# A change to a kernel

A Trainium2 kernel in raw Bass. Each change is traced through the code before it is run; then its result is given, and at the end why.

## The inputs

From the reference program:

~~~python
kernel_name = 'mk_seq_postln_d2_jaxref_r8_99eb1a'
~~~

The reference program's inputs, by name, type and shape:

~~~text
L0_attn_x: float32 [2, 1024, 128]
L0_attn_Wq: float32 [512, 128]
L0_attn_Wk: float32 [512, 128]
L0_attn_Wv: float32 [1024, 128]
L0_attn_Wg: float32 [1024, 128]
L0_attn_Wo: float32 [128, 1024]
L0_attn_gn_weight: float32 [1024]
L0_attn_gn_bias: float32 [1024]
L0_ffn_norm1_w: float32 [128]
L0_ffn_norm2_w: float32 [128]
L0_ffn_Wq: float32 [128, 128]
L0_ffn_Wdkv: float32 [64, 128]
L0_ffn_Wuk: float32 [128, 64]
L0_ffn_Wuv: float32 [128, 64]
L0_ffn_Wo: float32 [128, 128]
L0_ffn_ln_g: float32 [64]
L0_ffn_ln_b: float32 [64]
L0_ffn_gate_w: float32 [4, 128]
L0_ffn_gate_b: float32 [4]
L0_ffn_W1: float32 [4, 512, 128]
L0_ffn_b1: float32 [4, 512]
L0_ffn_W2: float32 [4, 128, 512]
L0_ffn_b2: float32 [4, 128]
L1_attn_Wq: float32 [128, 128]
L1_attn_bq: float32 [128]
L1_attn_Wk: float32 [128, 128]
L1_attn_bk: float32 [128]
L1_attn_Wv: float32 [128, 128]
L1_attn_bv: float32 [128]
L1_attn_Wo: float32 [128, 128]
L1_ffn_weight: float32 [128, 128]
~~~

## The kernel

This version passes the check below. Parts that the changes do not touch are left out, as marked.

~~~python
from contextlib import ExitStack
from itertools import accumulate
import concourse.bass as bass
from concourse import mybir
import numpy as np
F32 = mybir.dt.float32
BF16 = mybir.dt.bfloat16
I32 = mybir.dt.int32
U32 = mybir.dt.uint32
ALU = mybir.AluOpType
ACT = mybir.ActivationFunctionType
AX = mybir.AxisListType
P = 128
B, T = 2, 1024
NT = T // P
NTILE = B * NT
RH, RD, RV = 8, 64, 128
AH, AD = 16, 8
HG = 4
NG = AH // HG
NS = 3
VROWS, VW = 32, AD + 1
KV = 64
NE, HID = 4, 512
EM = HID // P
PARTS = 3
HALF = 64
Q_OF, K_OF = (0, 0, 0, 1, 1, 1, 2), (0, 1, 2, 0, 1, 2, 0)
NPROD = len(Q_OF)
SROWS = NPROD * AD
MROWS = SROWS + PARTS
EROWS = MROWS + 2
RSQRT_SEED = float(0x5F3759DF)
MASKED = -1e30
NEG = -1e9
QSCALE = AD ** -0.5
C = 512
QT = C // P
MAXIMA = HG * QT
O_LAG, N_LAG, Y_LAG = 2, 4, 6
SORTED = NT + NE - 1
W1S = 4
PROBS = 3
def as_bf16(a):
    u = np.ascontiguousarray(a, dtype=np.float32).view(np.uint32)
    half = ((u + 0x7FFF + ((u >> 16) & 1)) >> 16).astype(np.uint16)
    return np.ascontiguousarray(half).view(np.float32)
def constants():
# ... lines 49 to 77 left out
    c["c_kcos"] = np.tile(cos8, (AH, 1)).astype(f)
    c["c_ksin"] = np.tile(sin8, (AH, 1)).astype(f)
# ... lines 80 to 106 left out
def swap_halves(w):
    return w.reshape(AH, 2, AD // 2, -1)[:, ::-1].reshape(AH * AD, -1)
# ... lines 109 to 144 left out
    def __init__(self, tensor, words):
        self.tensor, self.words, self.at, self.most = tensor, words, 0, 0
    def tile(self, *shape, dtype=F32, rows=P):
        n = int(np.prod(shape))
        words = n if dtype != BF16 else (n + 1) // 2
        a = self.tensor[0:rows, self.at:self.at + words]
        self.at += words
        self.most = max(self.most, self.at)
        assert self.at <= self.words, (self.at, self.words)
        if dtype != F32:
            a = a.bitcast(dtype)
        if len(shape) == 1:
            return a
        names = " ".join("abcde"[:len(shape)])
        sizes = {k: s for k, s in zip("abcde", shape)}
        return a.rearrange(f"p ({names}) -> p {names}", **sizes)
def build(nc, d, out, phases=5):
    ctx = ExitStack()
    with ctx:
        words = 52000
        A = Arena(ctx.enter_context(nc.sbuf_tensor("arena", [P, words], F32)), words)
        PS = ctx.enter_context(nc.psum_tensor("banks", [P, 8, 512], F32))
        def sem(name):
            return ctx.enter_context(nc.semaphore(name))
        def bank(b):
            return PS[:, b, :]
        def pair(q):
            return PS[:, 2 * q:2 * q + 2, :].rearrange("p b n -> p (b n)")
        q_dram = nc.dram_tensor("q_products", [2, B, P, NPROD, T], BF16, kind="Internal").ap()
        k_dram = nc.dram_tensor("k_products", [2, B, P, NPROD, T], BF16, kind="Internal").ap()
        xs_dram = [nc.dram_tensor(f"sorted_rows_{b}", [SORTED * P, P + 1], F32, kind="Internal").ap() for b in range(B)]
        ys_dram = [nc.dram_tensor(f"expert_rows_{b}", [T + SORTED * P, P], F32, kind="Internal").ap() for b in range(B)]
        X = A.tile(NTILE, P)
        ident = A.tile(P)
        masks = A.tile(12, P, dtype=BF16)
        identb = masks[:, 9, :]
        stats = A.tile(NTILE, 6)
        mv = A.tile(NTILE, 2)
        newt = A.tile(2, 16)
        rstd = A.tile(16)
        epst = A.tile(2)
        sq = A.tile(P)
        xss, xrr, shift = A.tile(NTILE), A.tile(NTILE), A.tile(NTILE)
        U = A.tile(NTILE, P)
        common_end = A.at
        wqk, wv, wg = A.tile(2 * RH * RD), A.tile(RH * RV), A.tile(RH * RV)
        wo = A.tile(RH, P)
        gn = A.tile(2, RH)
        decay, gchunk = A.tile(RH * P), A.tile(4 * P)
        rcos, rsin = A.tile(NT, RD // 2), A.tile(NT, RD // 2)
        gq, gk = A.tile(RH), A.tile(RH)
        stacks_at = A.at
        XT = A.tile(NTILE, P)
        rc, rs = A.tile(2 * RH * RD), A.tile(2 * RH * RD)
        rot = [A.tile(2 * RH * RD) for _ in range(2)]
        outputs_at = A.at
        qd = [A.tile(RH * RD) for _ in range(2)]
        kd = [A.tile(RH * RD) for _ in range(2)]
        qkT = A.tile(8, P)
        vv = [A.tile(RH, P) for _ in range(2)]
        sm = A.tile(RH, P)
        state = [A.tile(4 * P) for _ in range(2)]
        stdec = A.tile(4 * P)
        oc = [A.tile(RH, P) for _ in range(2)]
        wmean, gvar, grs, gnt = A.tile(RH), A.tile(RH), A.tile(RH), A.tile(2, RH)
        osq = A.tile(RH, P)
        on = A.tile(RH, P)
        sig = A.tile(RH, P)
        ga = A.tile(RH, P)
        uu = A.tile(RH, P)
        retention_end = A.at
        V = A.tile(B, NT, AH, VW)
        mx = [A.tile(2, MAXIMA) for _ in range(2)]
        nm1, nm2 = A.tile(P, rows=MAXIMA), A.tile(P, rows=MAXIMA)
        nmp = [A.tile(PARTS, P, dtype=BF16, rows=MAXIMA) for _ in range(2)]
        pick_at = A.at
        kq = [[A.tile(C) for _ in range(2)] for _ in range(2)]
        hn_at = A.at
        rem = [[A.tile(C) for _ in range(2)] for _ in range(2)]
        parts = [[A.tile(PARTS, C, dtype=BF16) for _ in range(2)] for _ in range(2)]
        lst, lmv = A.tile(QT, 6), [A.tile(QT, 2) for _ in range(2)]
        lvar, lrs, ltmp = ([A.tile(QT) for _ in range(2)] for _ in range(3))
        latent_at = A.at
        wq2, wuk2 = A.tile(2, P), A.tile(2, P, rows=KV)
        wdkv, wuv = A.tile(KV), A.tile(P, rows=KV)
        norms, lnp = A.tile(2), A.tile(2, rows=KV)
        latent_end = A.at
        wout, token, bqs = A.tile(P), A.tile(NT), A.tile(1)
        table_at = A.at
        tab_cos, tab_sin = A.tile(T), A.tile(T)
        group_at = A.at
        hn_, hT = [A.tile(QT, P) for _ in range(2)], [A.tile(C) for _ in range(2)]
        lat, latT = [A.tile(QT, KV) for _ in range(2)], [A.tile(C, rows=KV) for _ in range(2)]
        raw = [[A.tile(C) for _ in range(2)] for _ in range(2)]
        group_end = A.at
        A.at = common_end
        Pr = [A.tile(HG, C) for _ in range(PROBS)]
        assert A.at <= stacks_at
        A.at = stacks_at
        slots = [(A.tile(2, 2, C, dtype=BF16), A.tile(2, T, dtype=BF16)) for _ in range(NS)]
        Qs, Ks = zip(*slots[1:], slots[0])
        assert A.at <= outputs_at
        A.at = outputs_at
        tw, twp, twn = A.tile(P), A.tile(P), A.tile(P)
        tsum, tsc, thalf = A.tile(1), A.tile(1), A.tile(1)
        ones = A.tile(P)
        t_xT = A.tile(NTILE, P)
        osb = A.tile(2, 512)
        rden = A.tile(NT // 2, HG)
        On = A.tile(NT, P)
        OT = A.tile(T)
        h2T, yg = A.tile(T), A.tile(NT, P)
        b2, w2 = A.tile(NE * P), A.tile(NE * EM, P)
        assert A.at <= retention_end
        A.at = table_at
        w1 = [A.tile(HID) for _ in range(W1S)]
        assert A.at <= group_at
        A.at = group_at
        xs, hsT, hid = A.tile(SORTED, P + 1), A.tile(SORTED * P), [A.tile(HID) for _ in range(2)]
        hn = A.tile(NT, P + 1)
        assert A.at <= group_end
        A.at = latent_at
        wqkv, bqk, bv = A.tile(3, P), A.tile(2), A.tile(P)
        gate, enorm = A.tile(NE), A.tile(2)
        assert A.at <= latent_end
        A.at = pick_at
        b1, gateb, steps = A.tile(NE * EM), A.tile(NE), A.tile(NT + SORTED + 1)
        logit, hot, top, left = A.tile(NT, NE), A.tile(NT, NE), A.tile(NT), A.tile(NT)
        hotb = A.tile(NT + 1, NE, dtype=BF16)
        rank, over, need, start = A.tile(NT, NE), A.tile(NE, NT), A.tile(NE), A.tile(NE)
        slot_f, slot_i = A.tile(NT), A.tile(NT, dtype=U32)
        past, whose = A.tile(SORTED + 1, NE - 1), A.tile(SORTED + 1)
        A.at += -A.at % 4
        whose_i = A.tile(2, SORTED + 1, dtype=I32)
        b1_of, pick1 = A.tile(SORTED + 1, EM), A.tile(SORTED + 1, EM)
# ... lines 280 to 306 left out
        PART_DMAS = (3, 3)
# ... lines 308 to 310 left out
        def chain(eng, s):
            def link(ins):
                counts[s.name] = counts.get(s.name, 0) + 1
                ins.then_inc(s, 1)
                eng.wait_ge(s, counts[s.name])
            return link
        def rsqrt(eng, link, y, v, tmp):
            link(eng.tensor_scalar(y.bitcast(I32), v.bitcast(I32), -0.5, RSQRT_SEED, ALU.mult, ALU.add))
            for k in range(3):
                link(eng.scalar_tensor_tensor(out=tmp, in0=y, scalar=-0.5, in1=y, op0=ALU.mult, op1=ALU.mult))
                link(eng.tensor_tensor(tmp, tmp, v, ALU.mult))
                ins = eng.scalar_tensor_tensor(out=y, in0=tmp, scalar=1.5, in1=y, op0=ALU.add, op1=ALU.mult)
                if k < 2:
                    link(ins)
            return ins
        def root_of(eng, link, y, v, tmp):
            link(eng.tensor_tensor(y, v, epst[:, 1:2].to_broadcast(list(v.shape)), ALU.pow))
            link(eng.tensor_tensor(tmp, y, y, ALU.mult))
            link(eng.tensor_tensor(tmp, tmp, v, ALU.mult))
            link(eng.tensor_scalar(tmp, tmp, -0.5, 1.5, ALU.mult, ALU.add))
            return eng.tensor_tensor(y, y, tmp, ALU.mult)
        def heads(a, n=RH):
            return a.rearrange("p (h v) -> p h v", h=n)
        def spread(a, n, w):
            return a.unsqueeze(2).to_broadcast([P, n, w])
        def statistics(v_, link, lo, hi):
            for i in range(lo, hi):
                ins = v_.bn_stats(stats[:, i, :], X[:, i, :])
            link(ins)
            for i in range(lo, hi):
                ins = v_.bn_aggr(mv[:, i, :], stats[:, i, :])
            link(ins)
        def parted(eng, kind, m):
            if m >= 0:
                eng.wait_ge(pj[kind], m + 1)
        def ready(e, s, n):
            if n >= 1:
                e.wait_ge(s, n)
        def stored_wait(eng, w, i):
            if i >= 2:
                eng.wait_ge(part_stored[w][i % 2], 16 * PART_DMAS[w] * (i // 2))
        def first_of(m):
            return NT - 1 + QT * m
        USES = {(first_of(m) + i // 2, i % 2): (kind, m) for m in range(2)
                for i, kind in enumerate("T A Q S L K KS V".split())}
        USE = {at: i for i, at in enumerate(sorted(USES))}
        def norm1_rooted(link, m):
            g_ = nc.gpsimd
            t = slice(QT * m, QT * (m + 1))
            link(g_.tensor_tensor(xss[:, t], newt[:, 1, t], newt[:, 1, t], ALU.mult))
            link(g_.tensor_tensor(xss[:, t], xss[:, t], mv[:, t, 1], ALU.mult))
            link(g_.tensor_scalar(xss[:, t], xss[:, t], 1e-6, None, ALU.add))
            return root_of(g_, link, xrr[:, t], xss[:, t], newt[:, 0, t])
        def norm1_scaled(m):
            for i in range(QT * m, QT * (m + 1)):
                ins = nc.vector.tensor_scalar(X[:, i, :], X[:, i, :], mv[:, i, 0:1], newt[:, 1, i:i + 1],
                                              ALU.subtract, ALU.mult)
            return ins
        def norm1_made(m):
            for i in range(QT * m, QT * (m + 1)):
                ins = nc.scalar.activation(hn_[m % 2][:, i % QT, :], X[:, i, :], ACT.Copy, scale=xrr[:, i:i + 1])
            return ins
        def latents_rooted(link, m):
            g_, c = nc.gpsimd, m % 2
            link(g_.tensor_scalar(lvar[c], lmv[c][:, :, 1], 1e-5, None, ALU.add))
            return root_of(g_, link, lrs[c], lvar[c], ltmp[c])
        def rotated(link, w, m):
            g_ = nc.gpsimd
            cols = slice(m % 2 * C, (m % 2 + 1) * C)
            link(g_.tensor_tensor(raw[w][0], raw[w][0], tab_cos[:, cols], ALU.mult))
            link(g_.tensor_tensor(raw[w][1], raw[w][1], tab_sin[:, cols], ALU.mult))
            return g_.tensor_tensor(kq[w][m % 2], raw[w][0], raw[w][1], ALU.add)
        def latents_statted(link, m):
            v_, c = nc.vector, m % 2
            for t in range(QT):
                ins = v_.bn_stats(lst[:, t, :], lat[c][:, t, :])
            link(ins)
            for t in range(QT):
                ins = v_.bn_aggr(lmv[c][:, t, :], lst[:, t, :])
            return ins
        def latents_scaled(m):
            c = m % 2
            for t in range(QT):
                ins = nc.vector.tensor_scalar(lat[c][:, t, :], lat[c][:, t, :], lmv[c][:, t, 0:1], lrs[c][:, t:t + 1],
                                              ALU.subtract, ALU.mult)
            return ins
        def gate_product(pe, i):
            for s in range(RH):
                ins = nc.tensor.matmul(bank(s // 4)[:, (s % 4) * P:(s % 4 + 1) * P],
                                       wg[:, s * P:(s + 1) * P], XT[:, i, :], start=True, stop=True)
            ins.then_inc(g_done, 1)
        def project_out(pe, i):
            pe.wait_ge(u_ready, i + 1)
            ready(pe, y_added, i)
            ready(pe, use_emptied, sum(at <= (i + 2, 1) for at in USES))
            for s in range(RH):
                ins = nc.tensor.matmul(bank(7)[:, 0:P], uu[:, s, :], wo[:, s, :],
                                       start=(s == 0), stop=(s == RH - 1))
            ins.then_inc(y_done, 1)
        def turn_normed(pe, i):
            pe.wait_ge(o_normed, i + 1)
            pe.wait_ge(sc_masked, min(i + 2, NTILE))
            for s in range(RH):
                ins = nc.tensor.transpose(bank(4 + s // 4)[:, (s % 4) * P:(s % 4 + 1) * P], on[:, s, :], ident)
            ins.then_inc(onT_done, 1)
        def keep_output(act, i):
            act.wait_ge(o_done, i + 1)
            ready(act, o_normed, i - 1)
            nc.scalar.activation(oc[i % 2].rearrange("p s t -> p (s t)"), pair(1), ACT.Copy).then_inc(o_kept, 1)
            act.wait_ge(o_kept, i + 1)
            ready(act, var_summed, i)
            nc.scalar.activation(osq, oc[i % 2], ACT.Square).then_inc(o_squared, 1)
        def affine(act, i):
            act.wait_ge(onT_done, i + 1)
            ready(act, u_ready, i)
            for s in range(RH):
                ins = nc.scalar.activation(ga[:, s, :], bank(4 + s // 4)[:, (s % 4) * P:(s % 4 + 1) * P],
                                           ACT.Identity, scale=gn[:, 0, s:s + 1], bias=gn[:, 1, s:s + 1])
            ins.then_inc(onT_affine, 1)
        def open_gate(act, i):
            act.wait_ge(g_done, i + 1)
            ready(act, u_ready, i)
            nc.scalar.activation(sig.rearrange("p s t -> p (s t)"), pair(0), ACT.Silu).then_inc(g_silu, 1)
        def sum_squares(dve, i):
            dve.wait_ge(o_squared, i + 1)
            ready(dve, o_rstd, i)
            nc.vector.tensor_reduce(gvar, osq, AX.X, ALU.add).then_inc(var_summed, 1)
        def gated(dve, i):
            dve.wait_ge(onT_affine, i + 1)
            dve.wait_ge(g_silu, i + 1)
            ready(dve, y_done, i)
            nc.vector.tensor_tensor(uu, ga, sig, ALU.mult).then_inc(u_ready, 1)
        def normalise(dve, i):
            dve.wait_ge(o_rstd, i + 1)
            ready(dve, onT_done, i)
            nc.vector.tensor_tensor(on, oc[i % 2], spread(grs, RH, P), ALU.mult).then_inc(o_normed, 1)
        def add_output(dve, link, i):
            v_ = nc.vector
            dve.wait_ge(y_done, i + 1)
            v_.tensor_tensor(X[:, i, :], bank(7)[:, 0:P], X[:, i, :], ALU.add).then_inc(y_added, 1)
            dve.wait_ge(y_added, i + 1)
            link(v_.bn_stats(stats[:, i, :], X[:, i, :]))
            link(v_.bn_aggr(mv[:, i, :], stats[:, i, :]))
        def group_root(pool, link, i):
            g_ = nc.gpsimd
            pool.wait_ge(var_summed, i + 1)
            link(g_.tensor_scalar(gvar, gvar, 1.0 / RV, 1e-5, ALU.mult, ALU.add))
            ready(pool, o_normed, i)
            root_of(g_, link, grs, gvar, gnt[:, 0, :]).then_inc(o_rstd, 1)
        def part0(w, m):
            return nc.scalar.activation(parts[w][m % 2][:, 0, :], kq[w][m % 2], ACT.Copy)
        def remainder(e_, w, m):
            return e_.tensor_tensor(rem[w][m % 2], kq[w][m % 2], parts[w][m % 2][:, 0, :], ALU.subtract)
        def part1(w, m):
            return nc.scalar.activation(parts[w][m % 2][:, 1, :], rem[w][m % 2], ACT.Copy)
        def part2(e_, w, m):
            return e_.tensor_tensor(parts[w][m % 2][:, 2, :], rem[w][m % 2], parts[w][m % 2][:, 1, :], ALU.subtract)
# ... lines 468 to 495 left out
            def turn_x(q):
                for k in range(4):
                    i = 4 * q + k
                    ins = nc.tensor.transpose(bank(2 + q)[:, k * P:(k + 1) * P], X[:, i, :], ident)
                ins.then_inc(xT_done, 1)
# ... lines 501 to 518 left out
                    ins = nc.tensor.matmul(bk, wq2[:, "QS".index(kind), :], hT[c], start=True, stop=True)
# ... lines 520 to 524 left out
                    ins = nc.tensor.matmul(bk, wuk2[:, ("K", "KS").index(kind), :], latT[c], start=True, stop=True)
# ... lines 526 to 530 left out
            def project_qk(n):
                for c in range(2):
                    ins = nc.tensor.matmul(bank(c), XT[:, n, :], wqk[:, c * 512:(c + 1) * 512], start=True, stop=True)
                ins.then_inc(qk_done, 1)
            def idle(n):
                for _ in range(n):
                    nc.tensor.matmul(bank(7)[:, 0:P], uu[:, 0, :], uu[:, 1, :], start=True, stop=True)
# ... lines 538 to 760 left out
        def _(act):
            s_ = nc.scalar
            link = chain(act, act_step)
            for q in range(4):
                act.wait_ge(xT_done, q + 1)
                s_.activation(XT[:, 4 * q:4 * q + 4, :], bank(2 + q).rearrange("p (k t) -> p k t", k=4),
                              ACT.Copy).then_inc(xT_copied, 1)
            def empty_bank7(n, slot):
                if (n, slot) not in USES:
# ... lines 770 to 792 left out
            for n in range(NTILE):
                if n >= 1:
                    keep_output(act, n - 1)
                if n < NTILE:
                    act.wait_ge(qkT_done, n + 1)
                    ready(act, o_done, n)
                    s_.activation(qkT.rearrange("p s t -> p (s t)"), pair(3), ACT.Copy).then_inc(qkT_copied, 1)
                if n >= 2:
                    affine(act, n - 2)
                if n < NTILE:
                    act.wait_ge(v_done, n + 1)
                    ready(act, o_done, n - 1)
                    s_.activation(vv[n % 2].rearrange("p s t -> p (s t)"), pair(1), ACT.Copy).then_inc(v_copied, 1)
                empty_bank7(n, 0)
                for m in range(2):
# ... lines 808 to 834 left out
        t_shift, t_late = sem("t_shift"), sem("t_late")
        u_squared, x2_ready = sem("u_squared"), sem("x2_ready")
        stack = [sem(f"stack_loaded_{k}") for k in range(NS)]
        stack_late = [sem(f"late_queries_loaded_{k}") for k in range(NS)]
        mrow = [sem(f"max_rows_loaded_{k}") for k in range(2)]
        ones_loaded = [sem(f"ones_loaded_{k}") for k in range(NS)]
        ring_full, ring_dve, ring_act = sem("ring_full"), sem("ring_used_by_dve"), sem("ring_used_by_act")
        score_done, exp_done, av_done = sem("score_done"), sem("exp_done"), sem("av_done")
        o_copied, mx_ready, m_split = sem("o_copied"), sem("mx_ready"), sem("m_split")
        e_picked, e_placed, e_steered, e_biased = (sem("e_" + k) for k in ("picked", "placed", "steered", "biased"))
        GROUPS = [range(4 * g, min(4 * g + 4, SORTED)) for g in range((SORTED + 3) // 4)]
        e_sorted = [sem(f"e_sorted_{b}") for b in range(B)]
        xs_loaded = [[sem(f"sorted_loaded_{b}_{g}") for g in range(len(GROUPS))] for b in range(B)]
        ys_put = [sem(f"expert_rows_put_{b}") for b in range(B)]
        ys_back = [sem(f"expert_rows_back_{h}") for h in range(2)]
        x_summed, x_statted, x_rooted, x1_ready = (sem("x_" + k) for k in ("summed", "statted", "rooted", "scaled"))
        BLOCKS = 2 * B * NG
        MS = 2 * BLOCKS
        RING = (2, 0)
        S_BANK, SCORES, AV_BANK = 4, 3, 7
        STACK_DMAS, LATE_DMAS = 4, 2
        LOAD_AT = {7: (0, 3), 10: (1, 4), 11: (9, 12)}
        LEADS, AHEAD = (12, 12), 8
        def tiles(m):
            return QT if m < BLOCKS and m % 2 == 0 else NT
        def first_unit(m):
            return sum(tiles(k) for k in range(m))
        us = [(m, j) for m in range(MS) for j in range(tiles(m))]
        NU = len(us)
        CROSS = first_unit(BLOCKS)
        def maxima_of(m, j):
            c = m % 2
            if m < BLOCKS:
                return (QT * (c + 1) - 1 - j % QT, c if j // QT == c else 0)
            return QT * c + j // 2, j % 2
        def queries(m, kt):
            c = m % 2
            return (c * C if m >= BLOCKS else max(kt * P, c * C)), (c + 1) * C
        def narrow(m, kt):
            lo, hi = queries(m, kt)
            return hi - lo <= C // 2
        def narrow_scan(m, j):
            qt, kc = maxima_of(m, j)
            return m < BLOCKS and kc == m % 2 and qt % QT < QT // 2
        score_use, exps_of = {}, []
        for s, (m, kt) in enumerate(us):
# ... lines 881 to 885 left out
        def scanned(u):
            if u < AHEAD:
                return u - AHEAD
            if u < 2 * LEADS[0] - AHEAD:
                return (u - AHEAD) // 2
            if u < CROSS:
                return u - LEADS[0]
            if u < CROSS + NT:
                return CROSS - 7 + (u - CROSS) // 2
            return max(u - LEADS[1], CROSS - 7 + NT // 2)
# ... lines 896 to 929 left out
        def order():
            after, midst, scans = {}, {}, {}
            for u in range(NU):
                scans.setdefault(scanned(u), []).append(u)
            for m in range(MS):
                end = first_unit(m + 1)
                if m == 1:
                    midst[scanned(end - 1) + 1] = [("M", m), ("split", m)]
                else:
                    after.setdefault(scanned(end - 1) + 1, []).extend([("M", m), ("split", m)])
                if m == MS - 1:
                    continue
                o_lag, n_lag, y_lag = (0, 1, 2) if m == MS - 2 else (O_LAG, N_LAG, Y_LAG)
                after.setdefault(end + 1 + o_lag, []).append(("O", m))
                if m // 2 % NG == NG - 1:
                    bc = (m // 2 // NG, m % 2)
                    after.setdefault(end + 1 + n_lag, []).append(("N", bc))
                    after.setdefault(end + 1 + y_lag, []).append(("Y", bc))
            for step, e in batch1_projections():
                after.setdefault(step, []).append(e)
            for b in range(B):
                for step, e in experts_of(b):
                    after.setdefault(step, []).append(e)
            for step, e in ((-13, ("ones", 0)), (-12, ("L", 0)), (-11, ("L", 1)), (-11, ("Ls", 0)), (-10, ("W", 0)), (-9, ("Ls", 1)), (-9, ("T", 0)),
                            (-8, ("T", 1)), (-8, ("P", 0)), (-8, ("R", 0)), (-7, ("P", 1)), (-6, ("R", 1)), (-5, ("Rs", 0)),
                            (-4, ("L", 2)), (-4, ("Rs", 1)), (-2, ("Ls", 2)), (-1, ("Ta", 2)), (-1, ("P", 2)), (-1, ("R", 2))):
                after.setdefault(NU + step, []).append(e)
            assert max(map(len, scans.values())) <= HG // 2
            seq = []
            for s in range(min(after), NU + 1):
                pairs = [("A", (u, x)) for u in scans.get(s, []) for x in range(1 if narrow_scan(*us[u]) else 2)]
                for x in range(2):
                    if (s, x) in score_use:
                        seq.append(("S", (s, x)))
                    seq += pairs[(x * len(pairs) + 1) // 2:((x + 1) * len(pairs) + 1) // 2]
                    if -6 <= s < 0:
                        seq.append(("warm", 2))
                    if 0 < s <= NU:
                        seq.append(("V", (s - 1, x)))
                    if x == 0:
                        seq += midst.get(s, [])
                seq += sorted(after.get(s, []), key=lambda e: (e[0] != "put") + (e[0] == "split"))
            last = (2 * B - 1, 1)
            return seq + [("O", MS - 1), ("N", last), ("Rs", 2), ("Y", last), ("L", 3), ("Ta", 3), ("P", 3), ("R", 3)]
        RINGED = "A M O N Y W T Ta P H G C x h y D k q v T0 Q QS lat KL K KS V0".split()
        BY_ACT, BY_BOTH = "M H x k q Ta T0 Q QS lat KL K KS V0".split(), "h"
        ring = [e for e in order() if e[0] in RINGED]
        place = {e: r for r, e in enumerate(ring)}
        by_dve = list(accumulate(int(e[0] not in BY_ACT) for e in ring))
        by_act = list(accumulate(int(e[0] in BY_ACT or e[0] in BY_BOTH) for e in ring))
        def emptied(eng, r):
            if ring[r][0] not in BY_ACT:
                eng.wait_ge(ring_dve, by_dve[r])
            if ring[r][0] in BY_ACT or ring[r][0] in BY_BOTH:
                eng.wait_ge(ring_act, by_act[r])
        def taken(eng, kind, k):
            emptied(eng, place[kind, k])
        def scored(m):
            return HG * first_unit(m + 1)
        def rows_of(b, i):
            return slice(i * P, (i + 1) * P)
        def attention():
            def ring_bank(r):
                return RING[r % len(RING)]
            @block.sync
            def _(sp):
                def store_parts(l, b):
                    for c in range(2):
# ... lines 998 to 1001 left out
                        for i in range(2):
                            sp.dma_start(q_dram[l, b, :, 3 * i:3 * i + 3, cols],
                                         q[:, i:i + 1, :].to_broadcast([P, 3, C])).then_inc(part_stored[0][c], 16)
                        sp.dma_start(q_dram[l, b, :, 6:7, cols], q[:, 2:3, :]).then_inc(part_stored[0][c], 16)
                        sp.wait_ge(pj["k_part2"], item + 1)
# ... lines 1007 to 1012 left out
                def load_stack(n, part):
# ... lines 1014 to 1016 left out
                    if n > 1:
                        at = LOAD_AT.get(n, (0, 8) if l else (4, 7))
                        sp.wait_ge(score_done, HG * max(first_unit(2 * (n - 2)) + at[part], 1))
                    for r in range(2):
                        rows, odd = slice(HALF * r, HALF * r + SROWS), slice(g * HG + r, (g + 1) * HG, 2)
# ... lines 1022 to 1032 left out
                def load_picks_of(b):
                    sp.dma_start(gateb, d["e_gateb"].to_broadcast([P, NE])).then_inc(load_picks, 16)
                    sp.dma_start(steps, d["c_steps"].to_broadcast([P, NT + SORTED + 1])).then_inc(load_picks, 16)
                    sp.dma_start(b1, d["e_b1"]).then_inc(load_picks, 16)
                def load_sorted(b):
                    sp.wait_ge(e_sorted[b], 16 * NT)
                    if b:
                        sp.wait_ge(ys_put[b - 1], 16 * SORTED)
                    rows = xs_dram[b].rearrange("(i p) o -> p i o", p=P)
                    for g, tiles_ in enumerate(GROUPS):
                        t = slice(tiles_[0], tiles_[-1] + 1)
                        sp.dma_start(xs[:, t, :], rows[:, t, :]).then_inc(xs_loaded[b][g], 16)
                def load_steer(b):
                    sp.wait_ge(e_steered, b + 1)
                    _, values = nc.values_load_multi_w_load_instructions(
                        whose_i[0:1, 0, :], (mybir.EngineType.SP,), min_val=0, max_val=(NE - 1) * HID,
                        skip_runtime_bounds_check_because="a count of at most 3 of 3 comparisons, times 512")
                    return values
                def load_w1(b, i, steer):
                    z = b * SORTED + i
                    if z >= W1S:
                        sp.wait_ge(ring_full, place["h", divmod(z - W1S, SORTED)] + 1)
                    sp.dma_start(w1[z % W1S], d["e_w1"][:, bass.ds(steer[i], HID)]).then_inc(load_w1s[z % W1S], 16)
                def fetch_rows(b):
                    sp.wait_ge(ys_put[b], 16 * SORTED)
                    sp.wait_ge(x_summed, 2 * b)
                    rows = ys_dram[b][0:T].rearrange("(t p) o -> p t o", p=P)
                    for c in range(2):
                        t = slice(QT * c, QT * (c + 1))
                        sp.dma_start(yg[:, t, :], rows[:, t, :]).then_inc(ys_back[c], 16)
                def load_all(n):
                    load_stack(n, 0)
                    load_stack(n, 1)
                def route(b, paced):
                    steer = load_steer(b)
                    load_sorted(b)
                    for i in range(W1S):
                        sp.wait_ge(score_done, HG * (paced + i // 2))
                        load_w1(b, i, steer)
                    for i in range(W1S, SORTED):
                        load_w1(b, i, steer)
# ... lines 1074 to 1088 left out
                for t, src in ((gate, d["e_gate"]), (enorm, d["k_norm"]), (w2, d["e_w2"])):
                    sp.dma_start(t, src).then_inc(load_gate, 16)
                sp.dma_start(b2, d["e_b2"].to_broadcast([P, NE * P])).then_inc(load_gate, 16)
                load_picks_of(0)
                for t, name in ((wqkv, "a_wqkv"), (bqk, "a_bqk")):
                    sp.dma_start(t, d[name]).then_inc(load4, 16)
                sp.dma_start(bv, d["a_bv"].to_broadcast([P, P])).then_inc(load4, 16)
                load_all(5)
                load_all(6)
# ... lines 1098 to 1117 left out
            def _(pool):
                g_ = nc.gpsimd
                link = chain(pool, pool_step)
                for kind, k in order():
# ... lines 1122 to 1143 left out
                        link(g_.tensor_tensor(nm2, nm1, part[0], ALU.subtract))
                        link(g_.tensor_copy(part[1], nm2))
                        g_.tensor_tensor(part[2], nm2, part[1], ALU.subtract).then_inc(m_split, 1)
                        pool.wait_ge(m_split, k + 1)
                        if n >= NS:
                            pool.wait_ge(score_done, scored(k - 2 * NS))
                        for i in range(PARTS):
                            rows = Qs[n % NS][SROWS + i:SROWS + i + HALF + 1:HALF, c].rearrange("r x (j q) -> r (x j) q", q=P)
                            g_.dma_start(rows, nmp[k % 2][:, i, :]).then_inc(mrow[k % 2], 16)
                    elif kind == "norm":
                        t = slice(k * NT, (k + 1) * NT)
                        if k == 0:
                            taken(pool, "V0", 3)
                            link(g_.tensor_copy(hn[:, :, P].bitcast(U32), token.bitcast(U32)))
                        pool.wait_ge(u_squared, 4 * (k + 1))
                        link(g_.tensor_scalar(xss[:, t], xss[:, t], 1.0 / P, 1e-6, ALU.mult, ALU.add))
                        link(root_of(g_, link, xrr[:, t], xss[:, t], newt[:, 0, t]))
                        g_.tensor_tensor(hn[:, :, 0:P], U[:, t, :], spread(xrr[:, t], NT, P), ALU.mult) \
                          .then_inc(e_normed, 1)
# ... lines 1163 to 1222 left out
            def _(pe):
                pe.wait_ge(load["mask"], 16)
                def warm(bk, n):
                    for _ in range(n):
                        nc.tensor.matmul(bk, identb, masks[:, 4:8, :].rearrange("p m q -> p (m q)"), start=True, stop=True)
                steer = [None] * B
                why = "a count of at most 3 of 3 comparisons, times 512"
                for kind, k in order():
# ... lines 1231 to 1293 left out
                        nc.tensor.matmul(bk, wq2[:, ("Q", "QS").index(kind), :], hT[k % 2], start=True, stop=True) \
# ... lines 1295 to 1297 left out
                        nc.tensor.matmul(bk, wuk2[:, ("K", "KS").index(kind), :], latT[k % 2], start=True, stop=True) \
# ... lines 1299 to 1358 left out
                    elif kind == "V":
# ... lines 1360 to 1363 left out
                        if x == 0:
                            if u == 0:
                                pe.wait_ge(av_cleared, 1)
                            pe.wait_ge(exp_done, HG * (u + 1))
                            if kt == 0:
                                ready(pe, o_copied, m)
                                if m < BLOCKS and b and g == 0:
                                    taken(pe, "V0", 3)
                                if m >= BLOCKS and g == 0:
                                    taken(pe, "v", 2 * b + 1)
                        lo, hi = queries(m, kt)
                        o = max(lo - c * C, x * C // 2)
                        end = (x + 1) * C // 2
                        for h in range(HG if o < end else 0):
                            ins = nc.tensor.matmul(PS[h * VROWS:h * VROWS + VW, AV_BANK, o:end], V[:, b, kt, HG * g + h, :],
                                                   Pr[u % PROBS][:, h, o:end],
                                                   start=(kt == 0 and x == 0), stop=(kt == tiles(m) - 1), skip_group_check=True)
                        if x == 1:
                            ins.then_inc(av_done, 1)
                    elif kind == "O":
                        pe.wait_ge(o_copied, k + 1)
                        for t in range(QT):
                            ins = nc.tensor.transpose(bk[:, t * P:(t + 1) * P], osb[:, k % 2, t * P:(t + 1) * P], ident)
                        ins.then_inc(ring_full, 1)
                    elif kind == "N":
                        b, c = k
                        taken(pe, "O", 2 * (NG * (b + 1) - 1) + c)
                        for t in range(QT):
                            ins = nc.tensor.transpose(bk[:, t * P:(t + 1) * P], On[:, QT * c + t, :], ident)
                        ins.then_inc(ring_full, 1)
                    elif kind == "Y":
                        b, c = k
                        taken(pe, "N", k)
                        if b == B and c == 0:
                            pe.wait_ge(load4, 64)
                        for t in range(QT):
# ... lines 1400 to 1472 left out
                    elif kind == "W":
                        pe.wait_ge(t_abs, 1)
                        pe.wait_ge(t_ones, 1)
                        nc.tensor.matmul(bk[:, 0:1], ones, tsum, start=True, stop=True).then_inc(ring_full, 1)
                    elif kind in ("T", "Ta"):
                        pe.wait_ge(x2_ready, k + 1)
# ... lines 1479 to 1490 left out
            def _(act):
                link = chain(act, act_step)
                s_ = nc.scalar
                for kind, k in order():
# ... lines 1495 to 1501 left out
                    elif kind == "S":
# ... lines 1503 to 1513 left out
                        for par in range(2):
                            use = score_use[s, x] + par
                            scores = bank(S_BANK + use % SCORES)
                            act.wait_ge(score_done, exps_of[use])
                            if narrow(m, kt):
                                s_.activation(Pr[s % PROBS][:, par:HG:2, o:C],
                                              scores.rearrange("p (y e) -> p y e", y=2)[:, :, 0:C - o], ACT.Exp) \
                                  .then_inc(exp_done, HG // 2)
                            else:
                                s_.activation(Pr[s % PROBS][:, 2 * x + par, o:C], scores[:, o:C], ACT.Exp) \
                                  .then_inc(exp_done, 1)
                    elif kind == "W":
                        act.wait_ge(load5, 16)
                        s_.activation(twp, tw, ACT.Abs, accum_out=tsum).then_inc(t_abs, 1)
                    elif kind == "V":
                        u, x = k
                        m, kt = us[u]
                        if x == 1 and kt == tiles(m) - 1:
                            act.wait_ge(av_done, u + 1)
                            if m >= 2:
                                act.wait_ge(ring_full, place["O", m - 2] + 1)
                            s_.activation(osb[:, m % 2, :], bank(AV_BANK), ACT.Copy).then_inc(o_copied, 1)
                    elif kind == "square":
                        b, q = k
# ... lines 1538 to 1548 left out
                    elif kind == "T0":
                        act.wait_ge(ring_full, place[kind, k] + 1)
                        s_.activation(hT[k % 2], bank(ring_bank(place[kind, k])), ACT.Copy, scale=norms[:, 0:1]) \
                          .then_inc(ring_act, 1)
                    elif kind in ("Q", "QS"):
                        act.wait_ge(ring_full, place[kind, k] + 1)
                        parted(act, "q_full", k - 1)
                        s_.activation(raw[0][("Q", "QS").index(kind)], bank(ring_bank(place[kind, k])), ACT.Copy, scale=QSCALE) \
                          .then_inc(ring_act, 1)
                    elif kind in ("K", "KS"):
                        act.wait_ge(ring_full, place[kind, k] + 1)
                        parted(act, "k_full", k - 1)
                        s_.activation(raw[1][("K", "KS").index(kind)], bank(ring_bank(place[kind, k])), ACT.Copy) \
                          .then_inc(ring_act, 1)
                    elif kind == "lat":
                        act.wait_ge(ring_full, place[kind, k] + 1)
                        s_.activation(lat[k % 2].rearrange("p t e -> p (t e)"), bank(ring_bank(place[kind, k]))[:, 0:QT * KV],
                                      ACT.Copy).then_inc(ring_act, 1)
                    elif kind == "KL":
                        act.wait_ge(ring_full, place[kind, k] + 1)
                        s_.activation(latT[k % 2], bank(ring_bank(place[kind, k]))[0:KV, :], ACT.Identity, scale=lnp[:, 0:1],
                                      bias=lnp[:, 1:2]).then_inc(ring_act, 1)
                    elif kind == "V0":
                        c = k - 2
                        act.wait_ge(ring_full, place[kind, k] + 1)
                        s_.activation(V[:, 1, 4 * c:4 * c + 4, :, 0:AD].rearrange("p t h e -> p (t h) e"),
                                      bank(ring_bank(place[kind, k])).rearrange("p (x e) -> p x e", e=AD), ACT.Copy) \
                          .then_inc(ring_act, 1)
                    elif kind == "M":
                        r = place[kind, k]
                        act.wait_ge(ring_full, r + 1)
                        ready(act, m_split, k)
                        s_.activation(nm1, bank(ring_bank(r))[0:MAXIMA, 0:P], ACT.Copy, scale=-1.0).then_inc(ring_act, 1)
                    elif kind == "H":
                        r = place[kind, k]
                        act.wait_ge(ring_full, r + 1)
                        act.wait_ge(load_gate, 64)
                        s_.activation(h2T[:, k[1] * C:(k[1] + 1) * C], bank(ring_bank(r)), ACT.Copy,
                                      scale=enorm[:, 1:2]).then_inc(ring_act, 1)
                    elif kind == "x":
                        b, g = k
# ... lines 1590 to 1592 left out
                        s_.activation(hsT[:, g * C:g * C + w], bank(ring_bank(r))[:, 0:w], ACT.Copy,
                                      scale=enorm[:, 1:2]).then_inc(ring_act, 1)
                    elif kind == "h":
                        b, i = k
# ... lines 1597 to 1610 left out
                    elif kind == "q":
# ... lines 1612 to 1615 left out
                        s_.activation(kq[0][k % 2], bank(ring_bank(r)), ACT.Identity, bias=bqs, scale=QSCALE) \
                          .then_inc(ring_act, 1)
                    elif kind == "Ta":
                        r = place[kind, k]
                        act.wait_ge(ring_full, r + 1)
                        s_.activation(t_xT[:, QT * k:QT * (k + 1), :], bank(ring_bank(r)).rearrange("p (t o) -> p t o", t=QT),
                                      ACT.Copy).then_inc(ring_act, 1)
                    elif kind in ("Ls", "Rs") and k == 2 or kind in ("L", "R") and k == 3:
                        act.wait_ge(x2_shift if kind[0] == "L" else t_shift, k - B + 1)
# ... lines 1625 to 1639 left out
            def _(dve):
                v_ = nc.vector
                link = chain(dve, dve_step)
                def shifted(lo, hi):
                    return v_.scalar_tensor_tensor(out=shift[:, lo:hi], in0=mv[:, lo:hi, 0], scalar=-1.0,
                                                   in1=newt[:, 1, lo:hi], op0=ALU.mult, op1=ALU.mult)
                def scaled(kind, k):
                    lo, hi = k * QT, (k + 1) * QT
                    if k >= B:
                        shifted(lo + QT // 2, hi).then_inc(x2_shift if kind[0] == "L" else t_shift, 1)
                    for i in range(lo, lo + QT // 2 if k >= B or kind[0] == "R" else hi):
                        ins = v_.tensor_scalar(X[:, i, :], X[:, i, :], mv[:, i, 0:1], newt[:, 1, i:i + 1],
                                               ALU.subtract, ALU.mult)
                    ins.then_inc(x2_ready if kind[0] == "L" else t_normed, 1)
                steer = [None] * B
                for kind, k in order():
# ... lines 1656 to 1668 left out
                    elif kind == "D17b":
                        add_output(dve, link, k)
                        v_.memset(bank(AV_BANK), 0.0).then_inc(av_cleared, 1)
                    elif kind == "A":
                        u, x = k
# ... lines 1674 to 1679 left out
                        if both:
                            v_.tensor_reduce(of, two_banks.rearrange("p r (y e) -> p r y e", y=2)[:, :, :, 0:width],
                                             AX.X, ALU.max).then_inc(ring_dve, 1)
                        else:
                            v_.tensor_reduce(of[:, :, x], two_banks[:, :, 0:width], AX.X, ALU.max).then_inc(ring_dve, 1)
                        if (both or x == HG // 2 - 1) and j == tiles(m) - 1:
                            taken(dve, "A", k)
                            one, two = (mx[m % 2][:, kc, :] for kc in range(2))
                            if tiles(m) == QT:
                                two = one
                            v_.tensor_tensor(one, one, two, ALU.max).then_inc(mx_ready, 1)
                    elif kind == "O":
                        n, c = divmod(k, 2)
                        g = n % NG
                        o4 = bk.rearrange("p (t h e) -> p t h e", t=QT, h=HG)
                        link(v_.reciprocal(rden, o4[:, :, :, AD]))
                        dst = On[:, QT * c:QT * (c + 1), HG * AD * g:HG * AD * (g + 1)]
                        v_.tensor_tensor(dst.rearrange("p t (h e) -> p t h e", h=HG), o4[:, :, :, 0:AD],
                                         rden.unsqueeze(3).to_broadcast([P, QT, HG, AD]),
                                         ALU.mult).then_inc(ring_dve, 1)
                        taken(dve, "O", k)
                    elif kind == "N":
                        b, c = k
                        v_.tensor_copy(OT[:, c * C:(c + 1) * C], bk).then_inc(ring_dve, 1)
                    elif kind == "Y":
                        b, c = k
                        t = slice(b % B * NT + QT * c, b % B * NT + QT * (c + 1))
                        y = bk.rearrange("p (t e) -> p t e", t=QT)
                        v_.tensor_tensor((U if b < B else X)[:, t, :], y, X[:, t, :], ALU.add).then_inc(ring_dve, 1)
                    elif kind == "G":
                        dve.wait_ge(load_picks, 48 * (k + 1))
                        v_.tensor_tensor(logit, bk[:, 0:NT * NE].rearrange("p (i e) -> p i e", e=NE),
                                         gateb.unsqueeze(1).to_broadcast([P, NT, NE]), ALU.add).then_inc(ring_dve, 1)
                        taken(dve, "G", k)
                        v_.memset(hotb[:, NT:, :], 0.0)
# ... lines 1715 to 1723 left out
                    elif kind == "C":
# ... lines 1725 to 1731 left out
                        v_.scalar_tensor_tensor(out=rank, in0=start.unsqueeze(1).to_broadcast([P, NT, NE]),
                                                scalar=float(P), in1=ranks[:, 0:NT, :],
                                                op0=ALU.mult, op1=ALU.add).then_inc(ring_dve, 1)
                        taken(dve, "C", k)
                        link(v_.tensor_tensor(rank, rank, hot, ALU.mult))
# ... lines 1737 to 1757 left out
                    elif kind == "h":
                        b, i = k
                        dve.wait_ge(e_biased, b + 1)
                        for z in range(EM // 2, EM):
                            cols = slice(z * P, (z + 1) * P)
                            ins = v_.tensor_scalar(hid[i % 2][:, cols], bank(ring_bank(r) + 1)[:, cols], b1_of[:, i, z:z + 1], 0.0,
                                                   ALU.add, ALU.max)
                        ins.then_inc(ring_dve, 1)
                    elif kind == "y":
                        b, i = k
# ... lines 1768 to 1772 left out
                        v_.tensor_tensor(xs[:, i, 0:P], bk[:, 0:P], b2[:, bass.ds(steer[b][i], P)],
                                         ALU.add).then_inc(ring_dve, 1)
                    elif kind == "stat":
                        b, c = k
# ... lines 1777 to 1845 left out
        def load_ones(sp, k):
            for r in range(2):
                k_rows = Ks[k][HALF * r + SROWS:HALF * r + EROWS].rearrange("p x t -> p (x t)").bitcast(F32)
                q_rows = Qs[k][HALF * r + MROWS:HALF * r + EROWS].rearrange("p c x t -> p (c x t)").bitcast(F32)
                sp.dma_start(k_rows, d["c_krows"]).then_inc(ones_loaded[k], 16)
                sp.dma_start(q_rows, d["c_qrows"]).then_inc(ones_loaded[k], 16)
        def finish():
            @block.sync
            def _(sp):
                rows = out.rearrange("(n p) d -> p n d", p=P)
                for q in range(NTILE // QT):
                    t = slice(q * QT, (q + 1) * QT)
                    sp.wait_ge(t_normed, q + 1)
                    if q < B:
                        sp.wait_ge(t_odd, q + 1)
                    else:
                        sp.wait_ge(t_late, q - B + 1)
                    sp.dma_start(rows[:, t, :], X[:, t, :]).then_inc(stored, 16)
                sp.wait_ge(stored, 16 * NTILE // QT)
# ... lines 1865 to 1867 left out
_OUT = (B, T, P)
def kernel(**inputs):
    import concourse.bacc as _bacc
    from concourse.bass_utils import run_bass_kernel_spmd as _run
    nc = _bacc.Bacc("TRN2", target_bir_lowering=False, num_devices=1)
    arrays = layout(inputs)
    d = {k: nc.dram_tensor(k, v.shape, mybir.dt.from_np(v.dtype), kind="ExternalInput").ap()
         for k, v in arrays.items()}
    out = nc.dram_tensor("out", (B * T, P), F32, kind="ExternalOutput").ap()
    build(nc, d, out)
    r = _run(nc, [arrays], core_ids=[0])
    return r.results[0]["out"].reshape(_OUT)
~~~

## The check

Each version is built for the chip and then run in the instruction-level simulator with its race detector on. The run must end, and the outputs must be finite and agree with the reference within bounds. A version can fail by a data race, a semaphore race, a deadlock, NaN or inf, wrong values, a read of memory that it has not written, or a refusal by the build. The simulator fills memory that was never written with NaN and refuses most reads of bytes that still belong to an earlier tile. The race detector takes semaphore waits and drains, with what follows from them, as order. Queue order serves between TensorE's matmuls and transposes, except in the row-tile case below; on another engine it does not order a compute instruction's write after an earlier compute instruction's read, whatever the distance. It also counts as data races, when nothing orders them, two engines on one PSUM bank and 32-partition quadrant, reads included; two matmuls from different row tiles of one tiling mode into one bank and quadrant; and two Pool instructions in which different Q7 cores both read or both write the same 16 partitions, the cores being counted from each operand's start partition. A wait on an engine's compute instruction covers its earlier compute instructions. Most reads of SBUF or PSUM bytes last written under another tensor's name are refused, padding included.

## Change 1, to the kernel above

~~~diff
--- before.py
+++ after.py
@@ -1372,12 +1372,14 @@
                                 if m >= BLOCKS and g == 0:
                                     taken(pe, "v", 2 * b + 1)
                         lo, hi = queries(m, kt)
-                        o = max(lo - c * C, x * C // 2)
-                        end = (x + 1) * C // 2
-                        for h in range(HG if o < end else 0):
-                            ins = nc.tensor.matmul(PS[h * VROWS:h * VROWS + VW, AV_BANK, o:end], V[:, b, kt, HG * g + h, :],
-                                                   Pr[u % PROBS][:, h, o:end],
-                                                   start=(kt == 0 and x == 0), stop=(kt == tiles(m) - 1), skip_group_check=True)
+                        for r in range(2):
+                            keys = slice(HALF * r, HALF * (r + 1))
+                            o = max(lo - c * C, (x ^ r) * C // 2)
+                            end = ((x ^ r) + 1) * C // 2
+                            for h in range(HG if o < end else 0):
+                                ins = nc.tensor.matmul(PS[h * VROWS:h * VROWS + VW, AV_BANK, o:end], V[keys, b, kt, HG * g + h, :],
+                                                       Pr[u % PROBS][keys, h, o:end], start=(kt == 0 and x == 0 and r == 0),
+                                                       stop=(kt == tiles(m) - 1 and x == 1), skip_group_check=True)
                         if x == 1:
                             ins.then_inc(av_done, 1)
                     elif kind == "O":
~~~

### Trace

1. The diff has one hunk, in the `"V"` branch of the TensorE order loop. It adds a loop `for r in range(2)`. The contraction is cut into `keys = slice(64*r, 64*(r+1))` for both `V` and `Pr[u % PROBS]`. The column half becomes `x ^ r`. `start` gains `r == 0` and `stop` gains `x == 1`. The output stays `PS[h*32:h*32+9, 7, o:end]`, since `AV_BANK` is 7. The `av_done` increment under `if x == 1` is textually unchanged.

2. Coverage, first unit: u=0, m=0, kt=0, c=0. `queries` gives lo = max(0, 0) = 0 and hi = 512.
 - x=0, r=0: o = max(0, 0) = 0, end = 256, keys 0-63.
 - x=0, r=1: o = max(0, 256) = 256, end = 512, keys 64-127.
 - x=1, r=0: o = 256, end = 512, keys 0-63.
 - x=1, r=1: o = 0, end = 256, keys 64-127.

 Each column half receives both key halves exactly once, so the sum over 128 keys is complete.

3. Coverage with a causal cut: m=1, c=1, kt=6. Here lo = 768 and lo - C = 256.
 - x=0, r=0: o = 256, end = 256, so nothing is issued.
 - x=0, r=1: 256 to 512, keys 64-127.
 - x=1, r=0: 256 to 512, keys 0-63.
 - x=1, r=1: o = 256, end = 256, nothing.

 At kt=7, lo - C = 384, so x=0, r=1 and x=1, r=0 each cover 384 to 512. The columns come out complete here too. Could `ins` be stale at `ins.then_inc(av_done, 1)`? At x=1 the r=0 pass always has o at most 384 against end 512, so `ins` is a matmul of this unit, and the last one issued. The count remains one per unit.

4. Accumulate bits. At kt=0, x=0, r=0, each h issues with `start=True`. The Trainium skill (PSUM page) says such a matmul clears the bits of the whole 2 KiB bank on the written quadrants, here bank 7 and quadrant h. Then r=1 at x=0 has `start=False` and writes columns 256-511, whose bits are clear, so it overwrites. At x=1 both halves find their bits set and add. At kt=0, lo - c*C is 0 for every block (for c=1, max(0, 512) - 512; for m >= BLOCKS, directly), so the starting matmul is never skipped. If the writes land in issue order, the arithmetic is right. `stop` has no effect on the data, and the group check is skipped.

5. Inputs. Does any x=0 matmul now read a column of `Pr` that has not been produced? Both column halves are read at x=0, where formerly only the first was. The wait `pe.wait_ge(exp_done, HG * (u + 1))` sits under x == 0 and precedes both passes; it asks for 4 increments per unit. In ACT's `"S"` branch each x contributes either 2 increments of 1 or, if narrow, `HG // 2` per par. In which x the narrow form is issued is in omitted lines. The wait already stood for all heads at x=0, and each printed exponential writes through column C, so both column halves are there. Partition slices 0-63 and 64-127 lie inside the full 128-partition tiles that ACT writes. `V` and `Pr` start at the same partition in each matmul.

6. Operand legality. K=64 starting at partition 0 or 64 gives row position 0 or 64. Output partitions start at 0, 32, 64 or 96 with 9 rows, giving column tile h. These starts are among the 0/32/64/96 positions allowed, the output is fp32, and at most 256 columns stay in one bank. Both operands are fp32, as they were. No refusal follows from the printed lines.

7. Row tiles. Formerly K was 128, so every matmul of this branch used all the rows and there was only one row tile. Now the matmuls at u=0, x=0 are, in order:
 - r=0: h=0..3, rows 0-63, out partitions 32h..32h+8, bank 7, columns 0-255.
 - r=1: h=0..3, rows 64-127, out partitions 32h..32h+8, bank 7, columns 256-511.

 The pair with h=0 takes row tile 0 and row tile 64 of the same tiling mode (64 rows, 32 columns) and writes bank 7, quadrant 0 from both. The columns are disjoint. Does that separate them? The PSUM page of the Trainium skill counts a collision by bank and 32-partition quadrant, not by address. It states that two TensorE writes from different row tiles of one tiling mode into one bank and quadrant raise the error, or give wrong sums when small.

8. Is there an order between the two? Between r=0, h=0 and r=1, h=0 stand only the matmuls h=1, 2, 3. The only waits of the branch are under `if x == 0` before the loop. No increment is attached until `if x == 1`, after both passes, and no TensorE wait on `av_done` is printed inside the branch. TensorE queue order is the only thing left. The check's rule accepts that between TensorE's matmuls and transposes "except in the row-tile case below", and this pair is that case. The exchange `x ^ r` keeps concurrent tiles on different columns, which does not help: the quadrant and the bank are shared.

9. The same conflict occurs at x=1: r=0 writes columns 256-511 of quadrant h, r=1 writes 0-255. It also occurs across x in units where only one pass runs, for example m=1, kt=6. There row tile 64 at x=0 and row tile 0 at x=1 both write columns 256-511, even the same bytes, and any order would need a wait in between that the printed branch lacks. Every unit repeats it.

10. Readers of bank 7. ACT copies it after `act.wait_ge(av_done, u + 1)`. The increment is on the last matmul, and the TensorE page has matmuls completing in program order, so the hand-off to `osb` is not the first trouble. The start of a block still waits `ready(pe, o_copied, m)` before its kt=0 matmuls.

11. Weighing. Coverage, bits, inputs, increments and operand positions all hold, so wrong values, NaN and deadlock are not expected ahead of the conflict. The certain fault is the pair of unordered matmuls from row tiles 0 and 64 into bank 7, quadrant h, met already at u=0, x=0 on every schedule. The forecast is a data race of the PSUM bank kind, reported at the first attention-value unit.

Verdict before the run: it fails with a data race (chance of passing: 4 in 100).

### Result

The version failed with a data race.

~~~text
PsumBankConflict: PSUM bank conflict (core 0): PE WRITE(banks) and the earlier PE WRITE(banks) both use PSUM bank 7, partitions 0-31, and nothing orders them: the earlier instruction is PE instruction #1298 and engine PE is only synchronized with PE instructions through #1273. PSUM collision: two Tensor Engine matmuls from different row tiles (stationary operands at SBUF partitions 0 and 64, tiling mode 64x32) write the same PSUM bank quadrant (partitions 0-8 and 0-8) without ordering. The PE array runs different row tiles of one tiling mode concurrently; on trn2 this is NRT error 1004 (PSUM_COLLISION) at 4 or more fp32 columns per matmul and silently wrong sums at 1-2 columns.
Prior Instruction I-4480 :  PE Matmult wait:S[exp_done]>=4 out=[dt.float32@banks_set+3584:[[4096, 9], [1, 256]]] in=[dt.float32@arena_set+5346:[[52000, 64], [1, 256]], dt.float32@arena_set+32554:[[52000, 64], [1, 9]]] start_tensor_calc=True stop_tensor_calc=False tile_size=(64, 32) tile_position=(0, 0) 
Current Instruction I-4484 :  PE Matmult out=[dt.float32@banks_set+3840:[[4096, 9], [1, 256]]] in=[dt.float32@arena_set+3333602:[[52000, 64], [1, 256]], dt.float32@arena_set+3360554:[[52000, 64], [1, 9]]] start_tensor_calc=False stop_tensor_calc=False tile_size=(64, 32) tile_position=(64, 0) 
~~~

## Why change 1 failed

Another version passed the same check. Against the failing version (the hunks that bear on the fault; 7 others are left out):

~~~diff
--- before.py
+++ after.py
@@ -1372,14 +1391,12 @@
                                 if m >= BLOCKS and g == 0:
                                     taken(pe, "v", 2 * b + 1)
                         lo, hi = queries(m, kt)
-                        for r in range(2):
-                            keys = slice(HALF * r, HALF * (r + 1))
-                            o = max(lo - c * C, (x ^ r) * C // 2)
-                            end = ((x ^ r) + 1) * C // 2
-                            for h in range(HG if o < end else 0):
-                                ins = nc.tensor.matmul(PS[h * VROWS:h * VROWS + VW, AV_BANK, o:end], V[keys, b, kt, HG * g + h, :],
-                                                       Pr[u % PROBS][keys, h, o:end], start=(kt == 0 and x == 0 and r == 0),
-                                                       stop=(kt == tiles(m) - 1 and x == 1), skip_group_check=True)
+                        o = max(lo - c * C, x * C // 2)
+                        end = (x + 1) * C // 2
+                        for h in range(HG if o < end else 0):
+                            ins = nc.tensor.matmul(PS[h * VROWS:h * VROWS + VW, AV_BANK, o:end], V[:, b, kt, HG * g + h, :],
+                                                   Pr[u % PROBS][:, h, o:end],
+                                                   start=(kt == 0 and x == 0), stop=(kt == tiles(m) - 1), skip_group_check=True)
                         if x == 1:
                             ins.then_inc(av_done, 1)
                     elif kind == "O":
~~~

The added loop `for r in range(2)` with `keys = slice(HALF * r, HALF * (r + 1))` splits the 128-key contraction into stationary operands at SBUF partitions 0 and 64. The output `PS[h * VROWS:h * VROWS + VW, AV_BANK, o:end]` keeps the same bank and quadrant for both.

At u=0, x=0, I-4480 is r=0, h=0. It waits for `exp_done` >= 4 and writes offset 3584 = 7*512, bank 7 columns 0-255, at tile position (0, 0). I-4484 is r=1, h=0, after h=1, 2, 3. It writes offset 3840, columns 256-511 of the same bank and partitions 0-8, at position (64, 0). No wait stands between them; PE is synchronized only through #1273, while the earlier instruction is #1298.

The deciding rule is in the message, the stated check and the PSUM page: different row tiles of one tiling mode may not write one bank and quadrant unordered. The exchange `x ^ r` separates columns only.

The repair restores `V[:, b, kt, HG * g + h, :]` and `Pr[u % PROBS][:, h, o:end]`. With all 128 rows there is one row tile, so queue order suffices: a cure. That also protected the first kernel.

A chip would be harmed: the PSUM page reports error 1004 at 4 or more fp32 columns, and these matmuls write 256 each. This kernel on a chip: not run.

The trace in hindsight. Steps 7 and 8 decided it, naming the exact pair: h=0 at u=0, x=0, row tiles 0 and 64, bank 7, quadrant 0, with h=1, 2, 3 between. The ids 4480 and 4484 confirm the spacing, and "tiling mode 64x32" confirms step 7. 

Step 8's account of the waits covers only printed lines, since four lines at the head of the branch are left out; the message settles that none orders this pair. Step 9's conflict across x, and its "Every unit repeats it", rest partly on unseen lines: other PE work with left-out waits can stand between x=0 and x=1, and no run tested it. Step 5 left open in which x the narrow exponentials are issued; the result does not test it.

To carry over. When a matmul's contraction is split into partition slices that start at different row tiles, check whether the pieces write the same PSUM bank and 32-partition quadrant without a wait between them. Disjoint columns and TensorE queue order do not protect pieces of one tiling mode.
